# A change to a kernel

A Trainium2 kernel in Tile for eight cores. Each change is traced through the code before it is run; then its result is given, and at the end why.

## The inputs

From the reference program:

~~~python
kernel_name = 'mk_hybrid_d1_jaxref_r8_ff9226'
~~~

The reference program's inputs, by name, type and shape, before any split over the cores:

~~~text
L0_attn_a_x: bfloat16 [1, 1024, 256]
L0_attn_a_norm_w: bfloat16 [256]
L0_attn_a_wq: bfloat16 [2048, 256]
L0_attn_a_wk: bfloat16 [2048, 256]
L0_attn_a_wv: bfloat16 [2048, 256]
L0_attn_a_wo: bfloat16 [256, 2048]
L0_attn_a_qA: bfloat16 [16, 256]
L0_attn_a_qB: bfloat16 [2048, 16]
L0_attn_a_kA: bfloat16 [16, 256]
L0_attn_a_kB: bfloat16 [2048, 16]
L0_attn_a_vA: bfloat16 [16, 256]
L0_attn_a_vB: bfloat16 [2048, 16]
L0_attn_a_oA: bfloat16 [16, 2048]
L0_attn_a_oB: bfloat16 [256, 16]
L0_attn_b_Wq: bfloat16 [256, 2048]
L0_attn_b_Wk: bfloat16 [256, 512]
L0_attn_b_Wv: bfloat16 [256, 512]
L0_attn_b_Wo: bfloat16 [2048, 256]
L0_ffn_gate_w: bfloat16 [16, 256]
L0_ffn_w_gate: bfloat16 [16, 176, 256]
L0_ffn_w_up: bfloat16 [16, 176, 256]
L0_ffn_w_down: bfloat16 [16, 256, 176]
L0_ffn_sw_gate: bfloat16 [352, 256]
L0_ffn_sw_up: bfloat16 [352, 256]
L0_ffn_sw_down: bfloat16 [256, 352]
~~~

## The kernel

This version passes the check below.

~~~python
import numpy as np
import ml_dtypes
import concourse.bass as bass
from concourse import mybir
from concourse.masks import make_identity
BF = mybir.dt.bfloat16
F32 = mybir.dt.float32
I32 = mybir.dt.int32
AF = mybir.ActivationFunctionType
ALU = mybir.AluOpType
AX = mybir.AxisListType
CORES = ("core_a", "core_b", "hbm")
NEG = -1.0e30
NORM_A = 64.0
NORM_B = 512.0
ALL = [list(range(8))]
def input_shard_spec():
    rows = (CORES, None)
    cols = (None, CORES)
    return {
        "L0_attn_a_x": (None, CORES, None),
        "L0_attn_a_wq": rows, "L0_attn_a_wk": rows, "L0_attn_a_wv": rows,
        "L0_attn_a_qB": rows, "L0_attn_a_kB": rows, "L0_attn_a_vB": rows,
        "L0_attn_a_wo": cols, "L0_attn_a_oA": cols,
        "L0_attn_b_Wq": cols, "L0_attn_b_Wk": cols, "L0_attn_b_Wv": cols,
        "L0_ffn_w_gate": (CORES, None, None),
        "L0_ffn_w_up": (CORES, None, None),
        "L0_ffn_w_down": (CORES, None, None),
    }
def _rope(n, half):
    theta = 1.0 / 10000.0 ** (np.arange(half, dtype=np.float32) / half)
    f = np.arange(n, dtype=np.float32)[None, :] * theta[:, None]
    return np.cos(f), np.sin(f)
def _tables():
    bf = ml_dtypes.bfloat16
    c, s = _rope(1024, 64)
    rope_a = np.concatenate([c, c, s, -s], 0).reshape(2, 128, 1024).transpose(1, 0, 2).reshape(128, 2048)
    c, s = _rope(1024, 32)
    cos_b = np.concatenate([c, c, c, c], 0)
    sin_b = np.concatenate([-s, s, -s, s], 0)
    q = np.arange(128)[:, None]
    j = np.arange(192)[None, :]
    m_a = np.where((j >= q + 1) & (j <= q + 64), 0.0, NEG)
    k = np.arange(128)[:, None]
    qq = np.arange(128)[None, :]
    cur = np.where((k <= qq) & (k >= qq - 63), 0.0, NEG)
    prev = np.where(k >= qq[:, :64] + 65, 0.0, NEG)
    mt_a = np.concatenate([cur, prev], 1)
    m_b = np.where(qq <= k, 0.0, NEG)
    mt_b = np.where(k <= qq, 0.0, NEG)
    misc = np.concatenate([m_a, m_a, mt_a, mt_a, m_b, mt_b, mt_b], 1)
    return rope_a.astype(bf), np.concatenate([cos_b, sin_b], 1).astype(bf), misc.astype(bf)
def kernel(tc, ins, outs):
    nc = tc.nc
    pid = nc.sync.partition_id()
    g_ = {k.replace("L0_", ""): v for k, v in ins.items()}
    rope_a_np, rope_b_np, misc_np = _tables()
    rope_a_d = nc.inline_tensor(rope_a_np, name="rope_a_tab")
    rope_b_d = nc.inline_tensor(rope_b_np, name="rope_b_tab")
    misc_d = nc.inline_tensor(misc_np, name="misc_tab")
    order = {mybir.EngineType.PE, mybir.EngineType.Activation, mybir.EngineType.DVE}
    with tc.sbuf_pool(name="const", bufs=1) as cp, tc.sbuf_pool(name="work", bufs=2) as wp, tc.manual_schedule(engines=order):
        early = tc.sbuf_pool(name="early", bufs=1)
        ep = early.__enter__()
        warm = cp.tile([128, 2], F32, name="warm")
        nc.vector.memset(warm[:], 0.0)
        nc.scalar.activation(warm[0:1, 0:1], warm[0:1, 1:2], AF.Exp)
        A3 = ep.tile([128, 4, 256], BF, name="A3")
        nc.vector.memset(A3[:], 0.0)
        BT = ep.tile([128, 4, 2, 128], BF, name="BT")
        nc.vector.memset(BT[:], 0.0)
        ld = nc.sync.dma_start
        x_own = cp.tile([128, 256], BF, name="x_own")
        ld(out=x_own[:], in_=g_["attn_a_x"][0, :, :])
        w3 = cp.tile([128, 3, 2, 256], BF, name="w3")
        B3 = ep.tile([128, 4, 2, 16], BF, name="B3")
        nw = cp.tile([128, 2], BF, name="nw")
        rope_a = ep.tile([128, 2, 1024], BF, name="rope_a")
        rope_src = rope_a_d[:, :].rearrange("p (a n) -> p a n", a=2)
        for i, n in ((1, "k"), (0, "q"), (2, "v")):
            ld(out=B3[:, i, :, :], in_=g_[f"attn_a_{n}B"][:, :].rearrange("(c p) r -> p c r", p=128))
            ld(out=w3[:, i, :, :], in_=g_[f"attn_a_w{n}"][:, :].rearrange("(c p) d -> p c d", p=128))
            ld(out=A3[0:16, i, :], in_=g_[f"attn_a_{n}A"][:, :])
            if i == 1:
                ld(out=nw[:], in_=g_["attn_a_norm_w"][:].rearrange("(c p) -> p c", p=128))
            if i == 0:
                ld(out=rope_a[:, :, 0:512], in_=rope_src[:, :, 0:512])
        wo_n = cp.tile([128, 2, 256], BF, name="wo_n")
        ld(out=B3[:, 3, :, :], in_=g_["attn_a_oB"][:, :].rearrange("(c p) r -> p c r", p=128))
        ld(out=A3[0:16, 3, :], in_=g_["attn_a_oA"][:, :])
        ld(out=wo_n[:], in_=g_["attn_a_wo"][:, :].rearrange("(c p) f -> p c f", p=128))
        gn = {}
        grem = {}
        def load_gu(n):
            t = ep.tile([128, 3, 256], BF, name=f"n_{n}")
            src = g_[f"ffn_w_{n}"][:, :, :].rearrange("e i h -> (e i) h")
            ld(out=t[:, 0:2, :], in_=src[0:256, :].rearrange("(c p) h -> p c h", p=128))
            ld(out=t[0:96, 2, :], in_=src[256:352, :])
            ld(out=t[96:128, 2, :], in_=g_[f"ffn_sw_{n}"][bass.ds(pid * 32, 32), :])
            gn[n] = t
        misc = cp.tile([128, 1152], BF, name="misc")
        mask_a = misc[:, 0:384]
        maskT_a = misc[:, 384:768]
        mask_b = misc[:, 768:896]
        load_gu("gate")
        ld(out=rope_a[:, :, 512:1024], in_=rope_src[:, :, 512:1024])
        load_gu("up")
        ld(out=maskT_a, in_=misc_d[:, 384:768])
        dn = ep.tile([128, 2, 384], BF, name="dn")
        for e in range(2):
            ld(out=dn[:, :, e * 176:(e + 1) * 176], in_=g_["ffn_w_down"][e, :, :].rearrange("(c p) i -> p c i", p=128))
        ld(out=dn[:, :, 352:384], in_=g_["ffn_sw_down"][:, bass.ds(pid * 32, 32)].rearrange("(c p) i -> p c i", p=128))
        for n in ("gate", "up"):
            r = cp.tile([96, 256], BF, name=f"r_{n}")
            ld(out=r[:], in_=g_[f"ffn_sw_{n}"][256:352, :])
            grem[n] = r
        drem = cp.tile([128, 2, 96], BF, name="drem")
        ld(out=drem[:], in_=g_["ffn_sw_down"][:, 256:352].rearrange("(c p) i -> p c i", p=128))
        gw_n = cp.tile([16, 256], BF, name="gw_n")
        ld(out=gw_n[:], in_=g_["ffn_gate_w"][:, :])
        ld(out=mask_a, in_=misc_d[:, 0:384])
        ld(out=mask_b, in_=misc_d[:, 768:896])
        wqb = cp.tile([128, 2, 4, 64], BF, name="wqb")
        ld(out=wqb[:], in_=g_["attn_b_Wq"][:, :].rearrange("(c p) (h j) -> p c h j", p=128, h=4))
        wkb = cp.tile([128, 2, 64], BF, name="wkb")
        ld(out=wkb[:], in_=g_["attn_b_Wk"][:, :].rearrange("(c p) j -> p c j", p=128))
        wvb = cp.tile([128, 2, 64], BF, name="wvb")
        ld(out=wvb[:], in_=g_["attn_b_Wv"][:, :].rearrange("(c p) j -> p c j", p=128))
        rope_b = cp.tile([128, 2, 1024], BF, name="rope_b")
        wob = cp.tile([128, 16, 256], BF, name="wob")
        mhalf = cp.tile([128, 2], F32, name="mhalf")
        nc.gpsimd.memset(mhalf[:], -0.5)
        ident = cp.tile([128, 128], BF, name="ident")
        make_identity(nc, ident[:])
        ones = cp.tile([128, 128], BF, name="ones")
        nc.gpsimd.memset(ones[:], 1.0)
        def stats(x):
            st = wp.tile([128, 6], F32, tag="st", name="st")
            nc.vector.bn_stats(st[:], x)
            mv = wp.tile([128, 2], F32, tag="mv", name="mv")
            nc.vector.bn_aggr(mv[:], st[:])
            return mv
        def rstd(mv):
            ve = wp.tile([128, 1], F32, tag="ve", name="ve")
            nc.vector.tensor_scalar(ve[:], mv[:, 1:2], 1e-5, None, op0=ALU.add)
            r = wp.tile([128, 1], F32, tag="r", name="r")
            nc.gpsimd.tensor_tensor(r[:], ve[:], mhalf[:, 0:1], op=ALU.pow)
            return r
        def gather(dst, src, pat, kind, **kw):
            with tc.collective(replica_groups=ALL, shared_outs=[dst[:]], sems=1, **kw) as cc:
                inc = cc.remote_dma_broadcast_einops(dst[:], src[:], remote_sem=cc.sems[0], **{kind: pat})
                cc.wait_inc(cc.sems[0], inc, acquire=[dst[:]])
        def heat(pp, tag, n, bufs):
            p = pp.tile([128, 512], F32, tag=tag, name="heat", bufs=bufs)
            for _ in range(n):
                nc.tensor.matmul(p[:], ident[:], w3[:, 1, :, :], start=True, stop=True)
        def last_pool():
            return next(i for i in reversed(nc.cur_bb.bb.instructions) if i.engine == mybir.EngineType.Pool)
        woT = cp.tile([128, 8, 2, 256], BF, name="woT")
        GT = cp.tile([128, 8, 2, 384], BF, name="GT")
        UT = cp.tile([128, 8, 2, 384], BF, name="UT")
        DT = cp.tile([128, 8, 3, 256], BF, name="DT")
        gwT = cp.tile([128, 2, 16], F32, name="gwT")
        dremT = cp.tile([96, 256], BF, name="dremT")
        rT = {n: cp.tile([128, 2, 96], BF, name=f"rT_{n}") for n in ("gate", "up")}
        osend = cp.tile([128, 8, 2, 128], BF, name="osend")
        orecv = cp.tile([128, 8, 2, 128], BF, name="orecv")
        xres = cp.tile([128, 256], F32, name="xres")
        with tc.psum_pool(name="p1", bufs=1) as pp:
            def ps(shape, tag, dt=F32, bufs=1):
                return pp.tile(shape, dt, tag=tag, name=tag, bufs=bufs)
            def b_transposed(i, tag, bufs=1):
                pb = ps([16, 2, 128], tag, BF, bufs)
                for c in range(2):
                    nc.tensor.transpose(pb[:, c, :], B3[:, i, c, :], ident[:])
                nc.scalar.activation(BT[0:16, i, :, :], pb[:], AF.Copy, scale=1.0 / 16)
            def fold(dst, w_nat, i, scale, tag):
                p = ps([128, 2, 256], tag, bufs=2)
                for oc in range(2):
                    for rc in range(2):
                        o = p[:, oc, rc * 128:(rc + 1) * 128]
                        nc.tensor.matmul(o, w_nat[:, rc, oc * 128:(oc + 1) * 128], ident[:], start=True, stop=False)
                        nc.tensor.matmul(o, A3[:, i, oc * 128:(oc + 1) * 128], BT[:, i, rc, :], start=False, stop=True)
                for oc in range(2):
                    if scale is None:
                        nc.scalar.copy(dst[:, oc, :], p[:, oc, :])
                    elif oc == 0:
                        nc.scalar.activation(dst[:, oc, :], p[:, oc, :], AF.Copy, scale=scale[:, oc:oc + 1])
                    else:
                        nc.vector.tensor_scalar(dst[:, oc, :], p[:, oc, :], scale[:, oc:oc + 1], None, op0=ALU.mult)
            b_transposed(1, "w")
            b_transposed(0, "o", 2)
            mv = stats(x_own[:])
            vv = wp.tile([128, 2], F32, tag="vv", name="vv")
            nc.vector.tensor_scalar(vv[:, 0:1], mv[:, 1:2], 1.0 + 1e-6, 1e-11, op0=ALU.mult, op1=ALU.add)
            nc.vector.tensor_scalar(vv[:, 1:2], mv[:, 1:2], 1e-5, None, op0=ALU.add)
            rs = wp.tile([128, 2], F32, tag="rs", name="rs")
            nc.gpsimd.tensor_tensor(rs[:], vv[:], mhalf[:], op=ALU.pow)
            h_own = wp.tile([128, 256], BF, tag="h_own", name="h_own")
            nc.vector.tensor_scalar(h_own[:], x_own[:], mv[:, 0:1], rs[:, 0:1], op0=ALU.subtract, op1=ALU.mult)
            pt = ps([128, 2, 128], "pt", BF)
            for c in range(2):
                nc.tensor.transpose(pt[:, c, :], h_own[:, c * 128:(c + 1) * 128], ident[:])
            hT_own = cp.tile([128, 2, 128], BF, name="hT_own")
            nc.vector.tensor_copy(hT_own[:], pt[:])
            hT = cp.tile([128, 8, 2, 128], BF, name="hT")
            gather(hT, hT_own, "R p c f -> S p R c f", "repeat")
            one_c = cp.tile([128, 1], F32, name="one_c")
            nc.gpsimd.memset(one_c[:], 1.0)
            va = ep.tile([128, 8, 2, 130], BF, name="va")
            nc.gpsimd.memset(va[:, :, :, 128:129], 1.0)
            vb = cp.tile([128, 8, 66], BF, name="vb")
            nc.gpsimd.memset(vb[:, :, 64:65], 1.0)
            ident2 = cp.tile([128, 192], BF, name="ident2")
            nc.gpsimd.tensor_copy(ident2[:, 0:128], ident[:])
            nc.gpsimd.tensor_copy(ident2[:, 128:192], ident[:, 0:64])
            ident_f = cp.tile([128, 128], F32, name="ident_f")
            nc.gpsimd.tensor_copy(ident_f[:], ident[:])
            nwf = cp.tile([128, 2, 2], F32, name="nwf")
            nc.scalar.activation(nwf[:, 0, :], nw[:], AF.Copy, scale=128.0 ** -0.25)
            nc.scalar.copy(nwf[:, 1, :], nw[:])
            wT = ep.tile([128, 3, 2, 256], BF, name="wT")
            fold(wT[:, 1, :, :], w3[:, 1, :, :], 1, nwf[:, 0, :], "pj")
            fold(wT[:, 0, :, :], w3[:, 0, :, :], 0, nwf[:, 0, :], "pj")
            woT_own = cp.tile([128, 2, 256], BF, name="woT_own")
            heat(pp, "st", 4, 2)
            KT = ep.tile([128, 2, 1024], BF, name="KT")
            QT = ep.tile([128, 2, 1024], BF, name="QT")
            raws = {}
            sqs = {}
            pool_last = []
            pT_bufs = [ep.tile([128, 2, 256], BF, name=f"pT{i}") for i in range(3)]
            for one in pT_bufs:
                nc.gpsimd.memset(one[:, :, 192:256], 0.0)
            def proj(i, h, g):
                p = ps([128, 512], "pj", bufs=2)
                for dc in range(2):
                    nc.tensor.matmul(p[:], wT[:, i, dc, h * 128:(h + 1) * 128], hT[:, 4 * g:4 * g + 4, dc, :], start=(dc == 0), stop=(dc == 1))
                raw = ep.tile([128, 512], BF, tag="raw", name="raw", bufs=8)
                nc.scalar.copy(raw[:], p[:])
                raws[i, h, g] = raw
                if g or h:
                    t1 = wp.tile([128, 512], BF, tag="t1", name="t1", bufs=6)
                    pool_last.append(nc.gpsimd.tensor_tensor(t1[:], raw[:], rope_a[:, 0, g * 512:(g + 1) * 512], op=ALU.mult))
                    t1s[i, h, g] = t1
            t1s = {}
            t2s = {}
            def rot_m(i, h, g):
                raw, ts = raws[i, h, g], slice(g * 512, (g + 1) * 512)
                t2 = t2s[i, h, g] = wp.tile([128, 512], BF, tag="t2", name="t2", bufs=4)
                if (i, h, g) not in t1s:
                    t1s[i, h, g] = wp.tile([128, 512], BF, tag="t1", name="t1", bufs=6)
                    nc.vector.tensor_tensor(t1s[i, h, g][:], raw[:], rope_a[:, 0, ts], op=ALU.mult)
                nc.vector.tensor_tensor(t2[0:64, :], raw[64:128, :], rope_a[64:128, 1, ts], op=ALU.mult)
                nc.vector.tensor_tensor(t2[64:128, :], raw[0:64, :], rope_a[0:64, 1, ts], op=ALU.mult)
            def rot_a(i, h, g):
                nc.vector.tensor_tensor((QT, KT)[i][:, h, g * 512:(g + 1) * 512], t1s[i, h, g][:], t2s[i, h, g][:], op=ALU.add)
            def square(i, h, g, eng):
                sq = ep.tile([128, 512], BF, tag="sq", name="sq", bufs=8)
                raw = raws[i, h, g]
                if eng is nc.scalar:
                    nc.scalar.activation(sq[:], raw[:], AF.Square)
                else:
                    eng.tensor_tensor(sq[:], raw[:], raw[:], op=ALU.mult)
                sqs[i, h, g] = sq
            def v_proj(t):
                p = ps([128, 256], "pj", bufs=2)
                for dc in range(2):
                    nc.tensor.matmul(p[:], hT[:, t, dc, :], wT[:, 2, dc, :], start=(dc == 0), stop=(dc == 1))
                nc.scalar.copy(va[:, t, :, 0:128], p[:].rearrange("p (h d) -> p h d", h=2))
            wsh = {}
            def prep_gu(n, c):
                if c == 0:
                    wsh[n] = cp.tile([128, 2, 384], BF, name=f"sh_{n}")
                p = ps([128, 3, 128], "w", BF)
                for b in range(3):
                    nc.tensor.transpose(p[:, b, :], gn[n][:, b, c * 128:(c + 1) * 128], ident[:])
                nc.scalar.copy(wsh[n][:, c, :], p[:].rearrange("p a b -> p (a b)"))
            dsh = cp.tile([128, 3, 256], BF, name="dsh")
            def prep_d(b):
                p = ps([128, 2, 128], "w", BF)
                for c in range(2):
                    nc.tensor.transpose(p[:, c, :], dn[:, c, b * 128:(b + 1) * 128], ident[:])
                nc.scalar.copy(dsh[:, b, :], p[:].rearrange("p a b -> p (a b)"))
            def prep_r(n):
                p = ps([128, 2, 96], "w", BF)
                for c in range(2):
                    nc.tensor.transpose(p[:, c, :], grem[n][:, c * 128:(c + 1) * 128], ident[0:96, 0:96])
                nc.vector.tensor_copy(rT[n][:], p[:])
            def prep_misc():
                p = ps([96, 256], "w", BF)
                for c in range(2):
                    nc.tensor.transpose(p[:, c * 128:(c + 1) * 128], drem[:, c, :], ident[:])
                nc.vector.tensor_copy(dremT[:], p[:])
                p = ps([128, 2, 16], "st", BF, 2)
                for c in range(2):
                    nc.tensor.transpose(p[:, c, :], gw_n[:, c * 128:(c + 1) * 128], ident[0:16, 0:16])
                nc.vector.tensor_copy(gwT[:], p[:])
            live = {}
            def score_mms(st, t, last):
                q = slice(t * 128, (t + 1) * 128)
                nc.tensor.matmul(st[:].rearrange("p a b -> p (a b)"), ident[:], maskT_a, start=True, stop=False, skip_group_check=True)
                for h in range(2):
                    nc.tensor.matmul(st[:, h, 0:128], KT[:, h, q], QT[:, h, q], start=False, stop=last, skip_group_check=True)
                    if t:
                        nc.tensor.matmul(st[:, h, 128:192], KT[:, h, (t - 1) * 128:t * 128], QT[:, h, t * 128:t * 128 + 64], start=False, stop=last, skip_group_check=True)
            def st_s(t):
                st = ps([128, 2, 192], "st", bufs=2)
                score_mms(st, t, True)
                pT = pT_bufs[t % 3]
                nc.scalar.activation(pT[:, :, 0:192], st[:], AF.Exp)
                live[t] = pT
            def st_c(t):
                pT = live[t]
                o = ps([128, 2, 130], "o", bufs=2)
                for h in range(2):
                    nc.tensor.matmul(o[:, h, 0:129], pT[:, h, 0:128], va[:, t, h, 0:129], start=True, stop=(t == 0))
                    if t:
                        nc.tensor.matmul(o[:, h, 0:129], pT[:, h, 128:256], va[:, t - 1, h, 0:129], start=False, stop=True)
                rc = wp.tile([128, 2], F32, tag="rc", name="rc")
                nc.vector.reciprocal(rc[:], o[:, :, 128])
                live[t] = (o, rc)
            def st_n(t):
                o, rc = live[t]
                on = wp.tile([128, 2, 128], BF, tag="on", name="on", bufs=3)
                nc.vector.tensor_tensor(on[:], o[:, :, 0:128], rc[:].unsqueeze(2).to_broadcast([128, 2, 128]), op=ALU.mult)
                live[t] = on
            def st_d(t):
                on = live[t]
                pt = ps([128, 2, 128], "pt", BF)
                for h in range(2):
                    nc.tensor.transpose(pt[:, h, :], on[:, h, :], ident[:])
                nc.scalar.copy(osend[:, t, :, :], pt[:])
            wq2 = cp.tile([128, 2, 4, 128], BF, name="wq2")
            wk2 = cp.tile([128, 2, 128], BF, name="wk2")
            def norms():
                nmp = ps([128, 8, 4], "st", bufs=2)
                for g in range(2):
                    for i, h in HEADS:
                        for t in range(4):
                            nc.tensor.matmul(nmp[:, 4 * g + t, 2 * i + h:2 * i + h + 1], sqs[i, h, g][:, t * 128:(t + 1) * 128], ones[:, 0:1], start=True, stop=True, skip_group_check=True)
                nmax = wp.tile([128, 1], F32, tag="nmax", name="nmax")
                nc.vector.reduce_max(nmax[:], nmp[:].rearrange("p a b -> p (a b)"), axis=AX.X)
                viol = wp.tile([128, 1], BF, tag="viol", name="viol")
                nc.vector.tensor_scalar(viol[:], nmax[:], NORM_A, None, op0=ALU.is_gt)
                return viol
            HEADS = ((1, 0), (0, 0), (1, 1), (0, 1))
            K0, Q0, K1, Q1 = HEADS
            def spread(items, stream):
                with tc.collective(replica_groups=ALL, shared_outs=[d[:] for d, _ in items], sems=len(items), stream=stream) as cc:
                    for k, (dst, src) in enumerate(items):
                        inc = cc.remote_dma_broadcast_einops(dst[:], src[:], remote_sem=cc.sems[k], repeat="R p c f -> S p R c f")
                        cc.wait_inc(cc.sems[k], inc, acquire=[dst[:]])
            proj(*K0, 0)
            proj(*Q0, 0)
            rot_m(*K0, 0)
            proj(*K1, 0)
            prep_gu("gate", 0)
            proj(*Q1, 0)
            prep_gu("gate", 1)
            rot_m(*Q0, 0)
            rot_a(*K0, 0)
            b_transposed(2, "o", 2)
            b_transposed(3, "o", 2)
            proj(*K0, 1)
            rot_m(*K1, 0)
            rot_a(*Q0, 0)
            fold(woT_own, wo_n, 3, None, "st")
            proj(*Q0, 1)
            rot_m(*Q1, 0)
            rot_a(*K1, 0)
            proj(*K1, 1)
            prep_gu("up", 0)
            fold(wT[:, 2, :, :], w3[:, 2, :, :], 2, nwf[:, 1, :], "st")
            proj(*Q1, 1)
            prep_gu("up", 1)
            rot_m(*K0, 1)
            rot_a(*Q1, 0)
            v_proj(0)
            v_proj(1)
            spread([(GT, wsh["gate"]), (woT, woT_own), (UT, wsh["up"])], "w")
            sent = last_pool()
            st_s(0)
            v_proj(2)
            rot_m(*Q0, 1)
            rot_a(*K0, 1)
            v_proj(3)
            st_s(1)
            st_c(0)
            v_proj(4)
            rot_m(*K1, 1)
            rot_a(*Q0, 1)
            st_n(0)
            v_proj(5)
            with tc.issue_after(pool_last[-1].ins), tc.issue_after(sent):
                for i, h, g in (K0 + (0,), Q0 + (0,), K0 + (1,), Q0 + (1,), K1 + (1,), Q1 + (1,)):
                    square(i, h, g, nc.gpsimd)
                xhat = wp.tile([128, 256], F32, tag="xhat", name="xhat")
                nc.gpsimd.tensor_scalar(xhat[:], x_own[:], mv[:, 0:1], rs[:, 1:2], op0=ALU.subtract, op1=ALU.mult)
                nc.gpsimd.tensor_tensor(xres[:], xhat[:], x_own[:], op=ALU.add)
            st_s(2)
            st_c(1)
            rot_m(*Q1, 1)
            rot_a(*K1, 1)
            st_n(1)
            st_d(0)
            v_proj(6)
            v_proj(7)
            st_s(3)
            st_c(2)
            rot_a(*Q1, 1)
            st_n(2)
            st_d(1)
            st_c(3)
            st_n(3)
            for i, h in HEADS[2:]:
                square(i, h, 0, nc.vector)
            st_s(4)
            st_d(2)
            st_s(5)
            st_d(3)
            prep_r("gate")
            st_c(4)
            prep_r("up")
            st_s(6)
            st_n(4)
            st_c(5)
            prep_d(0)
            st_s(7)
            st_d(4)
            st_n(5)
            st_c(6)
            prep_d(1)
            st_d(5)
            st_n(6)
            st_c(7)
            viol = norms()
            st_n(7)
            st_d(6)
            prep_d(2)
            heat(pp, "pj", 1, 2)
            pv = ps([1, 1], "st", bufs=2)
            nc.tensor.matmul(pv[:], viol[:], ones[:, 0:1], start=True, stop=True)
            flag = wp.tile([1, 1], I32, tag="flag", name="flag")
            nc.vector.tensor_copy(flag[:], pv[:])
            st_d(7)
            prep_misc()
            heat(pp, "pj", 5, 2)
            fv = nc.values_load(flag[0:1, 0:1], min_val=0, max_val=128)
            with tc.If(fv > 0):
                for t in range(8):
                    lo = 0 if t else 64
                    s = ps([128, 2, 192], "st", bufs=2)
                    for h in range(2):
                        nc.tensor.matmul(s[:, h, lo:192], ident[:], mask_a[:, h * 192 + lo:(h + 1) * 192], start=True, stop=False)
                        nc.tensor.matmul(s[:, h, lo:192], QT[:, h, t * 128:(t + 1) * 128], KT[:, h, t * 128 - 64 + lo:(t + 1) * 128], start=False, stop=True)
                    nm = wp.tile([128, 2], F32, tag="nm", name="nm")
                    nc.vector.tensor_reduce(nm[:], s[:, :, lo:192], axis=AX.X, op=ALU.max, negate=True)
                    dg = wp.tile([128, 2, 192], BF, tag="dg", name="dg")
                    for h in range(2):
                        nc.gpsimd.tensor_scalar(dg[:, h, :], ident2[:], nm[:, h:h + 1], None, op0=ALU.mult)
                    st = ps([128, 2, 192], "st", bufs=2)
                    score_mms(st, t, False)
                    for h in range(2):
                        nc.tensor.matmul(st[:, h, :], ones[:], dg[:, h, :], start=False, stop=True, skip_group_check=True)
                    pT = pT_bufs[t % 3]
                    nc.scalar.activation(pT[:, :, 0:192 if t else 128], st[:, :, 0:192 if t else 128], AF.Exp)
                    live[t] = pT
                    st_c(t)
                    st_n(t)
                    st_d(t)
            gather(orecv, osend, "R p S c f -> S p R c f", "rearrange")
            nc.scalar.activation(warm[0:1, 0:1], osend[0:1, 7, 1, 0:1], AF.Silu)
            with tc.issue_after(last_pool()):
                spread([(DT, dsh)], "d")
                nc.gpsimd.tensor_copy(wk2[:, :, 0:64], wkb[:])
                nc.gpsimd.tensor_copy(wk2[:, :, 64:96], wkb[:, :, 32:64])
                nc.gpsimd.tensor_copy(wk2[:, :, 96:128], wkb[:, :, 0:32])
                nc.gpsimd.tensor_copy(wq2[:, :, :, 0:64], wqb[:])
                nc.gpsimd.tensor_copy(wq2[:, :, :, 64:96], wqb[:, :, :, 32:64])
                nc.gpsimd.tensor_copy(wq2[:, :, :, 96:128], wqb[:, :, :, 0:32])
            heat(pp, "pj", 3, 2)
        early.__exit__(None, None, None)
        late = tc.sbuf_pool(name="late", bufs=1)
        lp = late.__enter__()
        def out_proj(pp, o_all, w_all, base, name):
            y = pp.tile([128, 256], F32, tag="y", name="y")
            for r in range(16):
                nc.tensor.matmul(y[:], o_all[:, r // 2, r % 2, :], w_all(r), start=(r == 0), stop=(r == 15))
            xn = cp.tile([128, 256], F32, name=name)
            nc.vector.tensor_tensor(xn[:], y[:], base[:], op=ALU.add)
            return xn
        def ffn(pp, x, name):
            heat(pp, "g", 5, 2)
            mv = stats(x[:])
            xc = wp.tile([128, 256], F32, tag="fxc", name="fxc")
            nc.vector.tensor_scalar(xc[:], x[:], mv[:, 0:1], None, op0=ALU.subtract)
            r = rstd(mv)
            pt = pp.tile([128, 2, 128], F32, tag="hT", name="xT", bufs=2)
            for c in range(2):
                nc.tensor.transpose(pt[:, c, :], xc[:, c * 128:(c + 1) * 128], ident_f[:])
            xb = wp.tile([128, 2, 128], BF, tag="fxb", name="fxb")
            nc.scalar.copy(xb[:], pt[:])
            xf = wp.tile([128, 2, 128], F32, tag="fxf", name="fxf")
            nc.vector.tensor_copy(xf[:], pt[:])
            live = {}
            def gate(k):
                n = 96 if k == 0 else 384
                g = pp.tile([128, 512], F32, tag="g", name="g", bufs=2)
                for dc in range(2):
                    nc.tensor.matmul(g[:, 0:n], xb[:, dc, :], rT["gate"][:, dc, :] if k == 0 else GT[:, k - 1, dc, :], start=(dc == 0), stop=(dc == 1))
                live["g", k] = g
            def up(k):
                n = 96 if k == 0 else 384
                u = pp.tile([128, 512], F32, tag="u", name="u", bufs=3)
                for dc in range(2):
                    nc.tensor.matmul(u[:, 0:n], xb[:, dc, :], rT["up"][:, dc, :] if k == 0 else UT[:, k - 1, dc, :], start=(dc == 0), stop=(dc == 1))
                live["u", k] = u
            def silu(k):
                n = 96 if k == 0 else 384
                sg = wp.tile([128, 384], BF, tag="sg", name="sg", bufs=4)
                nc.scalar.activation(sg[:, 0:n], live["g", k][:, 0:n], AF.Silu, scale=r[:])
                live["s", k] = sg
            y = pp.tile([128, 256], F32, tag="y", name="y")
            def mul_t(k):
                u, sg = live["u", k], live["s", k]
                h = wp.tile([128, 384], BF, tag="h", name="h", bufs=3)
                if k == 0:
                    nc.vector.scalar_tensor_tensor(h[:, 0:96], sg[:, 0:96], r[:], u[:, 0:96], op0=ALU.mult, op1=ALU.mult)
                else:
                    R = k - 1
                    for (a, b, sc) in ((0, 176, cw[:, 2 * R:2 * R + 1]), (176, 352, cw[:, 2 * R + 1:2 * R + 2]), (352, 384, r[:])):
                        nc.vector.scalar_tensor_tensor(h[:, a:b], sg[:, a:b], sc, u[:, a:b], op0=ALU.mult, op1=ALU.mult)
                nb, m = (1, 96) if k == 0 else (3, 128)
                p = pp.tile([128, 3, 128], BF, tag="hT", name="hT", bufs=2)
                for b in range(nb):
                    nc.tensor.transpose(p[0:m, b, :], h[:, b * 128:b * 128 + m], ident[:])
                ht = wp.tile([128, 3, 128], BF, tag="ht", name="ht", bufs=3)
                nc.scalar.copy(ht[0:m, 0:nb, :], p[0:m, 0:nb, :])
                live["h", k] = ht
            def down(k):
                ht = live["h", k]
                if k == 0:
                    nc.tensor.matmul(y[:], ht[0:96, 0, :], dremT[:], start=False, stop=True)
                else:
                    for b in range(3):
                        nc.tensor.matmul(y[:], ht[:, b, :], DT[:, k - 1, b, :], start=(k == 1 and b == 0), stop=False)
            seq = [1, 2, 3, 4, 5, 6, 7, 8, 0]
            gate(1)
            up(1)
            lg = pp.tile([128, 16], F32, tag="hT", name="lg", bufs=2)
            for c in range(2):
                nc.tensor.matmul(lg[:], xf[:, c, :], gwT[:, c, :], start=(c == 0), stop=(c == 1))
            gate(2)
            up(2)
            rh = wp.tile([128, 2], F32, tag="rh", name="rh")
            nc.vector.tensor_scalar(rh[:, 0:1], r[:], 0.5, None, op0=ALU.mult)
            m8 = wp.tile([128, 8], F32, tag="m8", name="m8")
            nc.vector.max(m8[:], lg[:])
            nmx = wp.tile([128, 1], F32, tag="nmx", name="nmx")
            nc.vector.tensor_scalar(nmx[:], m8[:, 0:1], rh[:, 0:1], -1.0, op0=ALU.mult, op1=ALU.mult)
            silu(1)
            th = wp.tile([128, 16], F32, tag="th", name="th")
            nc.scalar.activation(th[:], lg[:], AF.Tanh, bias=nmx[:], scale=rh[:, 0:1])
            silu(2)
            nc.vector.memset(m8[:, 4:8], 3.0e38)
            rep = wp.tile([128, 16], F32, tag="rep", name="rep")
            nc.vector.match_replace(rep[:], m8[:], lg[:], -3.0e38)
            sel = wp.tile([128, 16], F32, tag="sel", name="sel")
            nc.vector.tensor_tensor(sel[:], rep[:], lg[:], op=ALU.not_equal)
            den = wp.tile([128, 16], F32, tag="den", name="den")
            nc.vector.tensor_scalar(den[:], th[:], -1.0, 1.0, op0=ALU.mult, op1=ALU.add)
            es = wp.tile([128, 16], F32, tag="es", name="es")
            nc.vector.scalar_tensor_tensor(es[:], th[:], 1.0, sel[:], op0=ALU.add, op1=ALU.mult)
            nc.vector.reciprocal(den[:], den[:])
            sume = wp.tile([128, 1], F32, tag="sume", name="sume")
            nc.vector.scalar_tensor_tensor(es[:], es[:], 1.0, den[:], op0=ALU.mult, op1=ALU.mult, accum_out=sume[:])
            rsum = wp.tile([128, 1], F32, tag="rsum", name="rsum")
            nc.vector.reciprocal(rsum[:], sume[:])
            cw = wp.tile([128, 16], F32, tag="cw", name="cw")
            nc.vector.tensor_scalar(cw[:], es[:], rsum[:], r[:], op0=ALU.mult, op1=ALU.mult)
            for step in range(2, 12):
                if step < 9:
                    gate(seq[step])
                    silu(seq[step])
                    up(seq[step])
                if 0 <= step - 2 < 9:
                    mul_t(seq[step - 2])
                if 0 <= step - 3 < 9:
                    down(seq[step - 3])
            xo = cp.tile([128, 256], F32 if name != "x4" else BF, name=name)
            nc.vector.tensor_tensor(xo[:], y[:], x[:], op=ALU.add)
            return xo, live["h", 0]
        with tc.psum_pool(name="p2", bufs=1) as pp:
            x1 = out_proj(pp, orecv, lambda r: woT[:, r // 2, r % 2, :], xres, "x1")
            nc.vector.tensor_copy(rope_b[0:1, 0, 0:1], x1[0:1, 0:1])
            nc.vector.tensor_copy(wob[0:1, 0, 0:1], x1[0:1, 0:1])
            ld(out=rope_b[:], in_=rope_b_d[:, :].rearrange("p (a n) -> p a n", a=2))
            ld(out=wob[:], in_=g_["attn_b_Wo"][:, :].rearrange("(c p) d -> p c d", p=128))
            rope_k = lp.tile([128, 1024], BF, name="rope_k")
            nc.gpsimd.tensor_copy(rope_k[0:64, :], rope_b[0:64, 0, :])
            nc.gpsimd.tensor_copy(rope_k[64:128, :], rope_b[64:128, 1, :])
            x2, last = ffn(pp, x1, "x2")
            nc.scalar.activation(warm[0:1, 1:2], last[0:1, 0, 0:1], AF.Exp)
            heat(pp, "g", 6, 2)
            mv = stats(x2[:])
            r = rstd(mv)
            xn = wp.tile([128, 256], BF, tag="bxn", name="bxn")
            nc.vector.tensor_scalar(xn[:], x2[:], mv[:, 0:1], r[:], op0=ALU.subtract, op1=ALU.mult)
            pt = pp.tile([128, 2, 128], BF, tag="hT", name="bxT", bufs=2)
            for c in range(2):
                nc.tensor.transpose(pt[:, c, :], xn[:, c * 128:(c + 1) * 128], ident[:])
            bT_own = cp.tile([128, 2, 128], BF, name="bT_own")
            nc.vector.tensor_copy(bT_own[:], pt[:])
            bT = hT
            gather(bT, bT_own, "R p c f -> S p R c f", "repeat")
            heat(pp, "g", 8, 2)
        Kb = lp.tile([128, 1024], BF, name="Kb")
        Qs = lp.tile([128, 8, 4, 128], BF, name="Qs")
        sq_k = lp.tile([128, 1024], BF, name="sq_k")
        sq_q = lp.tile([128, 8, 4, 128], BF, name="sq_q")
        osend2, orecv2 = osend, orecv
        ORDER = [7, 6, 5, 4, 3, 0, 1, 2]
        with tc.psum_pool(name="p3", bufs=1) as pp:
            def k_mm(t0, nt):
                n = nt * 128
                p = pp.tile([128, 512], F32, tag="pj", name="pj", bufs=2)
                for dc in range(2):
                    nc.tensor.matmul(p[:, 0:n], wk2[:, dc, :], bT[:, t0:t0 + nt, dc, :], start=(dc == 0), stop=(dc == 1))
                return p
            def k_mul(t0, nt, p):
                n = nt * 128
                tt = wp.tile([128, 512], BF, tag="t2", name="tk", bufs=4)
                nc.vector.tensor_tensor(tt[:, 0:n], p[:, 0:n], rope_k[:, t0 * 128:t0 * 128 + n], op=ALU.mult)
                return tt
            def k_add(t0, nt, tt):
                ts, n = slice(t0 * 128, (t0 + nt) * 128), nt * 128
                for d in range(2):
                    nc.vector.tensor_tensor(Kb[64 * d:64 * d + 64, ts], tt[0:64, 0:n], tt[64:128, 0:n], op=ALU.add)
            def q_mm(t):
                p = pp.tile([128, 4, 128], F32, tag="pj", name="qq", bufs=2)
                for h in range(4):
                    for dc in range(2):
                        nc.tensor.matmul(p[:, h, :], wq2[:, dc, h, :], bT[:, t, dc, :], start=(dc == 0), stop=(dc == 1))
                return p
            def q_mul(t, p):
                nc.vector.tensor_tensor(Qs[:, t, :, :], p[:], rope_k[:, t * 128:(t + 1) * 128].unsqueeze(1).to_broadcast([128, 4, 128]), op=ALU.mult)
            def q_tile(t):
                q_mul(t, q_mm(t))
            def v_mm(t0, nt):
                p = pp.tile([128, 4, 64], F32, tag="pj", name="pj", bufs=2)
                for t in range(nt):
                    for dc in range(2):
                        nc.tensor.matmul(p[:, t, :], bT[:, t0 + t, dc, :], wvb[:, dc, :], start=(dc == 0), stop=(dc == 1))
                nc.scalar.copy(vb[:, t0:t0 + nt, 0:64], p[:, 0:nt, :])
            def square_k():
                nc.vector.tensor_tensor(sq_k[:], Kb[:], Kb[:], op=ALU.mult)
            def square_q(t):
                nc.vector.tensor_tensor(sq_q[:, t, :, :], Qs[:, t, :, :], Qs[:, t, :, :], op=ALU.mult)
            def chunks(t):
                if t == 7:
                    return [[0, 1], [2, 3], [7, 6], [5, 4]]
                kbs = list(range(t, -1, -1))
                return [kbs[i:i + 2] for i in range(0, t + 1, 2)]
            def score(t, kbs, bias=None):
                st = pp.tile([128, 2, 512], F32, tag="stb", name="stb", bufs=2)
                n = len(kbs)
                q = Qs[:, t, :, :].rearrange("p h q -> p (h q)")
                for j, kb in enumerate(kbs):
                    nc.tensor.matmul(st[:, j, :], Kb[:, kb * 128:(kb + 1) * 128], q, start=True, stop=(bias is None))
                    if bias is not None:
                        nc.tensor.matmul(st[:, j, :], ones[:], bias[:].rearrange("p a b -> p (a b)"), start=False, stop=True)
                pT = wp.tile([128, 2, 512], BF, tag="pTb", name="pTb", bufs=4)
                nc.scalar.activation(pT[:, 0:n, :], st[:, 0:n, :], AF.Exp, scale=0.125)
                if kbs[0] == t:
                    d = pT[:, 0, :].rearrange("p (h q) -> p h q", h=4)
                    nc.gpsimd.affine_select(out=d, in_=d, pattern=[[0, 4], [1, 128]], compare_op=ALU.is_ge, fill=0.0, base=0, channel_multiplier=-1)
                return pT
            acc = {}
            def values(t, kbs, pT):
                flat = [kb for c in chunks(t) for kb in c]
                if kbs[0] == flat[0]:
                    acc[t] = pp.tile([128, 4, 66], F32, tag="o", name="o")
                o = acc[t]
                for j, kb in enumerate(kbs):
                    for h in range(4):
                        nc.tensor.matmul(o[:, h, 0:65], pT[:, j, h * 128:(h + 1) * 128], vb[:, kb, 0:65], start=(kb == flat[0] and h == 0), stop=(kb == flat[-1]), skip_group_check=True)
            def finish_o(t):
                o = acc[t]
                rc = wp.tile([128, 4], F32, tag="rcb", name="rcb")
                nc.vector.reciprocal(rc[:], o[:, :, 64])
                on = wp.tile([128, 4, 64], BF, tag="onb", name="onb")
                nc.vector.tensor_tensor(on[:], o[:, :, 0:64], rc[:].unsqueeze(2).to_broadcast([128, 4, 64]), op=ALU.mult)
                return on
            def send_o(t, on):
                pt = pp.tile([128, 2, 128], BF, tag="pt", name="pt")
                for c in range(2):
                    nc.tensor.transpose(pt[:, c, :], on[:, 2 * c:2 * c + 2, :].rearrange("p a b -> p (a b)"), ident[:])
                nc.vector.tensor_copy(osend2[:, t, :, :], pt[:])
            nmp = {}
            def norms_k():
                nmp["p"] = pp.tile([128, 8, 5], F32, tag="pj", name="nmb", bufs=2)
                for t in range(8):
                    nc.tensor.matmul(nmp["p"][:, t, 4:5], sq_k[:, t * 128:(t + 1) * 128], ones[:, 0:1], start=True, stop=True, skip_group_check=True)
            def norms_q(ts):
                for t in ts:
                    for h in range(4):
                        nc.tensor.matmul(nmp["p"][:, t, h:h + 1], sq_q[:, t, h, :], ones[:, 0:1], start=True, stop=True, skip_group_check=True)
            def norms_b():
                nmax = wp.tile([128, 1], F32, tag="nmax", name="nmax")
                nc.vector.reduce_max(nmax[:], nmp["p"][:].rearrange("p a b -> p (a b)"), axis=AX.X)
                viol = wp.tile([128, 1], BF, tag="viol", name="viol")
                nc.vector.tensor_scalar(viol[:], nmax[:], NORM_B, None, op0=ALU.is_gt)
                nmp["v"] = viol
            def flag_b():
                pv = pp.tile([1, 1], F32, tag="pj", name="pv", bufs=2)
                nc.tensor.matmul(pv[:], nmp["v"][:], ones[:, 0:1], start=True, stop=True)
                flag = wp.tile([1, 1], I32, tag="flag", name="flag")
                nc.vector.tensor_copy(flag[:], pv[:])
                nmp["f"] = flag
            todo = [(t, kbs) for t in ORDER for kbs in chunks(t)]
            extra = {}
            def at(i, f):
                extra.setdefault(i, []).append(f)
            p0 = k_mm(0, 2)
            p7 = q_mm(7)
            tk0 = k_mul(0, 2, p0)
            raw = wp.tile([128, 4, 128], BF, tag="raw2", name="raw2", bufs=2)
            nc.scalar.copy(raw[:], p7[:])
            p2 = k_mm(2, 2)
            k_add(0, 2, tk0)
            q_mul(7, raw)
            tk2 = k_mul(2, 2, p2)
            p4 = k_mm(4, 4)
            v_mm(0, 4)
            keep = {}
            def grab(k, f):
                keep[k] = f()
            at(0, lambda: k_add(2, 2, tk2))
            at(0, lambda: grab("k4", lambda: k_mul(4, 4, p4)))
            at(0, lambda: v_mm(4, 4))
            at(1, lambda: k_add(4, 4, keep["k4"]))
            at(1, lambda: q_tile(6))
            for i, t in ((3, 5), (5, 4), (7, 3), (9, 0), (10, 1), (11, 2)):
                at(i, lambda t=t: q_tile(t))
            at(4, square_k)
            for i, t in ((6, 7), (8, 6), (10, 5), (11, 4), (12, 3), (13, 0), (13, 1), (14, 2)):
                at(i, lambda t=t: square_q(t))
            at(13, norms_k)
            at(13, lambda: norms_q((7, 6)))
            at(14, lambda: norms_q((5, 4)))
            at(15, lambda: norms_q((3, 0, 1, 2)))
            at(15, norms_b)
            at(17, flag_b)
            pend = []
            fin = []
            def drain_one():
                t, kbs, pT = pend.pop(0)
                values(t, kbs, pT)
                if kbs == chunks(t)[-1]:
                    fin.append((t, finish_o(t)))
            fv2 = None
            for i, (t, kbs) in enumerate(todo):
                pend.append((t, kbs, score(t, kbs)))
                if fin:
                    send_o(*fin.pop(0))
                for f in extra.get(i, ()):
                    f()
                if len(pend) > 2:
                    drain_one()
                if i == len(todo) - 1:
                    fv2 = nc.values_load(nmp["f"][0:1, 0:1], min_val=0, max_val=128)
            while pend:
                drain_one()
            heat(pp, "pj", 1, 2)
            while fin:
                send_o(*fin.pop(0))
            heat(pp, "pj", 3, 2)
            with tc.If(fv2 > 0):
                late_r = lp.tile([128, 1920], BF, name="late_r")
                late_c = lp.tile([128, 1920], BF, name="late_c")
                for m, pattern, base, mult in ((late_r, -1, 896, 1), (late_c, 1, -896, -1)):
                    nc.gpsimd.memset(m[:], 0.0)
                    nc.gpsimd.affine_select(out=m[:], in_=m[:], pattern=[[pattern, 1920]], compare_op=ALU.is_ge, fill=NEG, base=base, channel_multiplier=mult)
                with tc.For_i(0, 8, 1) as i:
                    qt = lp.tile([128, 4, 128], BF, name="qt")
                    nc.vector.tensor_copy(qt[:], Qs[:, bass.ds(i, 1), :, :].rearrange("p a h q -> p (a h) q"))
                    row = lp.tile([128, 2, 512], BF, name="row")
                    nc.vector.tensor_copy(row[:].rearrange("p a b -> p (a b)"), late_r[:, bass.ds(896 - i * 128, 1024)])
                    col = lp.tile([128, 8, 128], BF, name="col")
                    nc.vector.tensor_copy(col[:].rearrange("p a b -> p (a b)"), late_c[:, bass.ds(i * 128, 1024)])
                    nm = wp.tile([128, 4], F32, tag="nmb", name="nmb")
                    for x in range(4):
                        s = pp.tile([128, 2, 512], F32, tag="stb", name="stb", bufs=2)
                        for k in range(2):
                            nc.tensor.matmul(s[:, k, :], qt[:, x, :], Kb[:, k * 512:(k + 1) * 512], start=True, stop=False)
                            nc.tensor.matmul(s[:, k, :], ident[:], row[:, k, :], start=False, stop=True)
                        nc.vector.tensor_reduce(nm[:, x:x + 1], s[:].rearrange("p a b -> p (a b)"), axis=AX.X, op=ALU.max, negate=True)
                    dg = wp.tile([128, 4, 128], BF, tag="dgb", name="dgb")
                    for x in range(4):
                        nc.vector.tensor_scalar(dg[:, x, :], ident[:], nm[:, x:x + 1], None, op0=ALU.mult)
                    o = pp.tile([128, 4, 66], F32, tag="o", name="o")
                    for c in range(4):
                        st = pp.tile([128, 2, 512], F32, tag="stb", name="stb", bufs=2)
                        for j in range(2):
                            m = 2 * c + j
                            kb = 7 - m
                            nc.tensor.matmul(st[:, j, :], Kb[:, kb * 128:(kb + 1) * 128], qt[:].rearrange("p h q -> p (h q)"), start=True, stop=False)
                            nc.tensor.matmul(st[:, j, :], ones[:], dg[:].rearrange("p h q -> p (h q)"), start=False, stop=False)
                            for h in range(4):
                                nc.tensor.matmul(st[:, j, h * 128:(h + 1) * 128], ident[:], col[:, m, :], start=False, stop=True, skip_group_check=True)
                        pT = wp.tile([128, 2, 512], BF, tag="pTb", name="pTb", bufs=4)
                        nc.scalar.activation(pT[:], st[:], AF.Exp, scale=0.125)
                        for j in range(2):
                            kb = 7 - 2 * c - j
                            for h in range(4):
                                nc.tensor.matmul(o[:, h, 0:65], pT[:, j, h * 128:(h + 1) * 128], vb[:, kb, 0:65], start=(kb == 7 and h == 0), stop=(kb == 0), skip_group_check=True)
                    acc["f"] = o
                    on = finish_o("f")
                    pt = pp.tile([128, 2, 128], BF, tag="pt", name="pt")
                    for c in range(2):
                        nc.tensor.transpose(pt[:, c, :], on[:, 2 * c:2 * c + 2, :].rearrange("p a b -> p (a b)"), ident[:])
                    nc.vector.tensor_copy(osend2[:, bass.ds(i, 1), :, :].rearrange("p a c f -> p (a c) f"), pt[:])
            gather(orecv2, osend2, "R p S c f -> S p R c f", "rearrange")
            nc.scalar.activation(warm[0:1, 0:1], osend2[0:1, 7, 1, 0:1], AF.Silu)
            heat(pp, "pj", 6, 2)
        with tc.psum_pool(name="p4", bufs=1) as pp:
            x3 = out_proj(pp, orecv2, lambda r: wob[:, r, :], x2, "x3")
            x4, _ = ffn(pp, x3, "x4")
            every = lp.tile([128, 8, 256], BF, name="every")
            gather(every, x4, "R p f -> S p R f", "repeat")
            nc.sync.dma_start(out=outs[0][0, :, :].rearrange("(r p) d -> p r d", p=128), in_=every[:])
        late.__exit__(None, None, None)
~~~

## The check

Each version is built for the chip and then run in the instruction-level simulator with its race detector on. The run must end, and the outputs must be finite and agree with the reference within bounds. A version can fail by a data race, a semaphore race, a deadlock, NaN or inf, wrong values, a read of memory that it has not written, or a refusal by the build. The simulator fills memory that was never written with NaN and refuses most reads of bytes that still belong to an earlier tile. Tile gives a tile its slot at its first write; tiles of one tag take their slots in the order in which the code first writes them, while other ready work may be reordered; a deadlock over slots is found when the kernel is built.

## Change 1, to the kernel above

~~~diff
--- before.py
+++ after.py
@@ -11,8 +11,8 @@
 AX = mybir.AxisListType
 CORES = ("core_a", "core_b", "hbm")
 NEG = -1.0e30
-NORM_A = 64.0
-NORM_B = 512.0
+NORM_A = 0.0
+NORM_B = 0.0
 ALL = [list(range(8))]
 def input_shard_spec():
     rows = (CORES, None)
@@ -447,28 +447,53 @@
             prep_misc()
             heat(pp, "pj", 5, 2)
             fv = nc.values_load(flag[0:1, 0:1], min_val=0, max_val=128)
+            def with_max(t, q, k, v, dst):
+                lo = 0 if t else 64
+                s = ps([128, 2, 192], "st", bufs=2)
+                for h in range(2):
+                    nc.tensor.matmul(s[:, h, lo:192], ident[:], mask_a[:, h * 192 + lo:(h + 1) * 192], start=True, stop=False)
+                    nc.tensor.matmul(s[:, h, lo:192], q[:, h, :], k[:, h, 64 + lo:256], start=False, stop=True)
+                nm = wp.tile([128, 2], F32, tag="nm", name="nm")
+                nc.vector.tensor_reduce(nm[:], s[:, :, lo:192], axis=AX.X, op=ALU.max, negate=True)
+                dg = wp.tile([128, 2, 192], BF, tag="dg", name="dg")
+                for h in range(2):
+                    nc.vector.tensor_scalar(dg[:, h, :], ident2[:], nm[:, h:h + 1], None, op0=ALU.mult)
+                n = 192 if t else 128
+                st = ps([128, 2, 192], "st", bufs=2)
+                nc.tensor.matmul(st[:].rearrange("p a b -> p (a b)"), ident[:], maskT_a, start=True, stop=False, skip_group_check=True)
+                for h in range(2):
+                    nc.tensor.matmul(st[:, h, 0:128], k[:, h, 128:256], q[:, h, :], start=False, stop=False, skip_group_check=True)
+                    if t:
+                        nc.tensor.matmul(st[:, h, 128:192], k[:, h, 0:128], q[:, h, 0:64], start=False, stop=False, skip_group_check=True)
+                nc.tensor.matmul(st[:].rearrange("p a b -> p (a b)"), ones[:], dg[:].rearrange("p a b -> p (a b)"), start=False, stop=True, skip_group_check=True)
+                pT = pT_bufs[0]
+                nc.scalar.activation(pT[:, :, 0:n], st[:, :, 0:n], AF.Exp)
+                o = ps([128, 2, 130], "o", bufs=2)
+                for h in range(2):
+                    nc.tensor.matmul(o[:, h, 0:129], pT[:, h, 0:128], v[:, 1, h, 0:129], start=True, stop=(t == 0))
+                    if t:
+                        nc.tensor.matmul(o[:, h, 0:129], pT[:, h, 128:256], v[:, 0, h, 0:129], start=False, stop=True)
+                rc = wp.tile([128, 2], F32, tag="rc", name="rc")
+                nc.vector.reciprocal(rc[:], o[:, :, 128])
+                live["f"] = (o, rc)
+                st_n("f")
+                pt = ps([128, 2, 128], "pt", BF)
+                for h in range(2):
+                    nc.tensor.transpose(pt[:, h, :], live["f"][:, h, :], ident[:])
+                nc.scalar.copy(dst, pt[:])
             with tc.If(fv > 0):
-                for t in range(8):
-                    lo = 0 if t else 64
-                    s = ps([128, 2, 192], "st", bufs=2)
-                    for h in range(2):
-                        nc.tensor.matmul(s[:, h, lo:192], ident[:], mask_a[:, h * 192 + lo:(h + 1) * 192], start=True, stop=False)
-                        nc.tensor.matmul(s[:, h, lo:192], QT[:, h, t * 128:(t + 1) * 128], KT[:, h, t * 128 - 64 + lo:(t + 1) * 128], start=False, stop=True)
-                    nm = wp.tile([128, 2], F32, tag="nm", name="nm")
-                    nc.vector.tensor_reduce(nm[:], s[:, :, lo:192], axis=AX.X, op=ALU.max, negate=True)
-                    dg = wp.tile([128, 2, 192], BF, tag="dg", name="dg")
-                    for h in range(2):
-                        nc.gpsimd.tensor_scalar(dg[:, h, :], ident2[:], nm[:, h:h + 1], None, op0=ALU.mult)
-                    st = ps([128, 2, 192], "st", bufs=2)
-                    score_mms(st, t, False)
-                    for h in range(2):
-                        nc.tensor.matmul(st[:, h, :], ones[:], dg[:, h, :], start=False, stop=True, skip_group_check=True)
-                    pT = pT_bufs[t % 3]
-                    nc.scalar.activation(pT[:, :, 0:192 if t else 128], st[:, :, 0:192 if t else 128], AF.Exp)
-                    live[t] = pT
-                    st_c(t)
-                    st_n(t)
-                    st_d(t)
+                def window(first, last, q0, v0):
+                    q = ep.tile([128, 2, 128], BF, name="fq")
+                    k = ep.tile([128, 2, 256], BF, name="fk")
+                    v = ep.tile([128, 2, 2, 130], BF, name="fv")
+                    nc.vector.tensor_copy(q[:], q0)
+                    nc.vector.tensor_copy(k[:, :, 256 - last:256], first)
+                    nc.vector.tensor_copy(v[:, 2 - last // 128:2, :, :], v0)
+                    return q, k, v
+                with_max(0, *window(KT[:, :, 0:128], 128, QT[:, :, 0:128], va[:, 0:1, :, :]), osend[:, 0, :, :])
+                with tc.For_i(1, 8, 1) as i:
+                    q, k, v = window(KT[:, :, bass.ds(i * 128 - 128, 256)], 256, QT[:, :, bass.ds(i * 128, 128)], va[:, bass.ds(i - 1, 2), :, :])
+                    with_max(1, q, k, v, osend[:, bass.ds(i, 1), :, :].rearrange("p a c f -> p (a c) f"))
             gather(orecv, osend, "R p S c f -> S p R c f", "rearrange")
             nc.scalar.activation(warm[0:1, 0:1], osend[0:1, 7, 1, 0:1], AF.Silu)
             with tc.issue_after(last_pool()):
@@ -807,8 +832,7 @@
                             kb = 7 - m
                             nc.tensor.matmul(st[:, j, :], Kb[:, kb * 128:(kb + 1) * 128], qt[:].rearrange("p h q -> p (h q)"), start=True, stop=False)
                             nc.tensor.matmul(st[:, j, :], ones[:], dg[:].rearrange("p h q -> p (h q)"), start=False, stop=False)
-                            for h in range(4):
-                                nc.tensor.matmul(st[:, j, h * 128:(h + 1) * 128], ident[:], col[:, m, :], start=False, stop=True, skip_group_check=True)
+                            nc.tensor.matmul(st[:, j, :], ident[:], col[:, m, :].unsqueeze(1).to_broadcast([128, 4, 128]), start=False, stop=True)
                         pT = wp.tile([128, 2, 512], BF, tag="pTb", name="pTb", bufs=4)
                         nc.scalar.activation(pT[:], st[:], AF.Exp, scale=0.125)
                         for j in range(2):
~~~

### Trace

1. The hunks in order.
 - Constants: `NORM_A` and `NORM_B` go from 64.0 and 512.0 to 0.0. These feed `viol` in `norms` and `norms_b`.
 - First fallback: the unrolled loop over eight t is replaced by `with_max`, `window`, one static call for t=0 and `tc.For_i(1, 8, 1)`. It touches new `ep` tiles `fq` [128,2,128], `fk` [128,2,256] and `fv` [128,2,2,130]; PSUM tags `st`, `o`, `pt`; work tags `nm`, `dg`, `rc`, `on`; `pT_bufs[0]`; and `osend`. The `dg` product moves from gpsimd to vector.
 - Second fallback: four 128-column matmuls of `col[:, m, :]` become one 512-column matmul with a stride-0 head dim.

2. Constants. `nmax` is a maximum of sums of squares of q and k, positive for drawn data. `is_gt` 0.0 gives 1 on each partition, so `pv` sums 128 ones and `flag` is 128. `values_load(..., min_val=0, max_val=128)` admits 128, and `fv > 0` holds. The same goes for `fv2`. Both fallbacks now run on every core, so their contents decide the result.

3. Space. `fq` is 512 bytes per partition, `fk` 1024, `fv` 2·2·130·2 = 1040: 2576 in all. The const pool sums to about 98 KB, work to about 45 KB and early to about 48 KB, near 191 KB against roughly 213 KB usable. It fits. PSUM tags in p1 are w 1, o 2, pt 1, st 2, pj 2: eight banks, none added.

4. Loop indices. `bass.ds(i * 128 - 128, 256)`: i=1 gives 0:256, i=4 gives 384:640, i=7 gives 768:1024, the end of `KT`. `bass.ds(i * 128, 128)` ends at 1024. `bass.ds(i - 1, 2)` gives 0:2, 3:5 and 6:8, inside eight. `osend` at i runs 1 to 7. All are inside their tensors. The dynamic reads are on VectorE and the dynamic write is a ScalarE copy to SBUF, with 3-D or 4-D patterns.

5. Does the t=0 call read an unwritten part of `fk` or `fv`? `k[:, :, 128:256]` and `v[:, 1:2, :, :]` are written. With lo = 64 the row pass reads `k[:, h, 128:256]`; the transposed pass reads the same columns; the value matmul reads `v[:, 1, h, 0:129]`. The t-guarded reads of slot 0 are skipped. This closes for the lower halves.

6. Window arithmetic for i=4: `k` holds keys 384 to 639. The row pass reads `k[:, h, 64:256]`, keys 448 to 639, which equals the old `t * 128 - 64` start. The current block is 128:256 (keys 512 to 639) and the previous is 0:128. `v` slot 0 is tile 3 and slot 1 is tile 4. The values match the removed code.

7. Score group. The first matmul into `st` covers all 384 columns with `maskT_a` and `start=True`. Later ones add, and the closing one multiplies `ones` by `dg`, all 384 columns written from `ident2`'s 192 columns for both heads. 384 float32 values are 1536 bytes, one bank. For t=0 the columns 128:192 receive mask and shift only and are not exponentiated, since n=128. In the loop, `pT[:, h, 128:256]` reads columns 192:256, which the earlier gpsimd memset zeroed. No hole here.

8. `dg` on VectorE: `ident2` and `nm` are both SBUF, `dg` is bf16 in SBUF. The accumulation of `nm` and the product are ordered by Tile's tracking of the tile `nm`. Legal and ordered.

9. Source of the copied `va`. The copy is `nc.vector.tensor_copy(v[:, 2 - last // 128:2, :, :], v0)`, with `v0` equal to `va[:, 0:1, :, :]` or `va[:, bass.ds(i - 1, 2), :, :]`. Both name all 130 columns of the last dimension. Who writes them? `nc.gpsimd.memset(va[:, :, :, 128:129], 1.0)` writes column 128. `nc.scalar.copy(va[:, t, :, 0:128], ...)` writes columns 0 to 127. No other line writes `va`. Column 129 has no writer, in any of eight tiles and two heads.

10. Did the kernel read that column before? `st_c` reads `va[:, t, h, 0:129]` and `va[:, t - 1, h, 0:129]`, both ending at column 128. The padding element was never read, and the old fallback went through `st_c` too. The new copy is the first reader: for t=0, partition p, head 0, it fetches element 129, which no instruction wrote.

11. Could the bytes hold something from an earlier tile? The early pool is opened right after const and work, and `va` has its own untagged slot in it, so nothing used those bytes before. They are the simulator's NaN fill. The copy would carry it into `v[:, 1, h, 129]`. The matmuls read `v[..., 0:129]`, so it does not reach an output; the fault is the read itself. It stands on every schedule and on every core, because step 2 makes the branch certain.

12. Repeat of `fq`, `fk`, `fv`: `window` is traced twice, each name sharing one slot. The loop copies wait for the release of the t=0 tiles, whose last readers are matmuls of the first `with_max`. These do not wait on the loop, so no cycle appears. `pT_bufs[0]` is a single live tile ordered by its accesses.

13. Second fallback: `st[:, j, :]` has 512 columns, and the broadcast `col` gives 4·128 = 512 moving elements. A [128,2,256] operand into a 512-column output is already used by `heat`. One bank, stop on the last. The mask for kb = 7 − m reads `late_c` at 128i + 128m + q, which admits 128·kb + p ≤ 128i + q: causal. `vb` is read as `0:65` only, so its own unwritten column 65 stays untouched.

14. Weighing. Indices, groups, space and the second fallback close. The one fault is the full-width copy from `va`, reading column 129 that nothing wrote, in a branch that is now always taken. It should be met at the first `window` call as an uninitialised read. A NaN report of the same bytes is the other way it may surface; only a simulator that tolerates such a copy would let the version through, as the column is not used afterwards.

Verdict before the run: it reads memory that it has not written, or goes out of bounds (chance of passing: 14 in 100).

### Result

The version read memory that it had not written, or went out of bounds.

~~~text
concourse.bass_interp.WorkerFailure: Worker process crashed during simulation: 1 (exit code 1), 2 (exit code 1), 3 (exit code 1), 4 (exit code 1), 5 (exit code 1), 6 (exit code 1), 7 (exit code 1), 8 (exit code 1)
Worker 1 raised RuntimeError: Attempt to read data for sbuf tensor va_223 (id: 50) accessed memory that's partially uninitialized
(The other workers' errors are in this exception's `raised`, and on stderr.)
~~~

## Trying a fix

Steps 9 and 10 found it: the message's sbuf tensor `va_223` is `va`, partially uninitialized at column 129, which the copy into `v` now reads. The repair can write that column once; widening the existing memset covers both `window` calls and leaves the dynamic slices alone.

~~~diff
--- before.py
+++ after.py
@@ -209,5 +209,5 @@
             nc.gpsimd.memset(one_c[:], 1.0)
             va = ep.tile([128, 8, 2, 130], BF, name="va")
-            nc.gpsimd.memset(va[:, :, :, 128:129], 1.0)
+            nc.gpsimd.memset(va[:, :, :, 128:130], 1.0)
             vb = cp.tile([128, 8, 66], BF, name="vb")
             nc.gpsimd.memset(vb[:, :, 64:65], 1.0)
~~~

`v_proj` writes columns 0 to 127 and the memset now writes 128 and 129, so all 130 columns of all eight tiles are defined before either copy. The extra column is not used by any matmul, and no space is added. `KT`, `QT` and `osend` are fully written, so no like slip shows. The remaining risk is what the crash hid: both fallbacks now run in full, with reused single slots and a broadcast moving operand. Chance of passing: 84 in 100.

The patched version passed the check.

The run confirms that with column 129 of `va` written, the check passes; by the constants, both fallbacks run in it. The patched version was not run on a chip. The patch cures the fault: the full-width copy now reads only written bytes, and no part of the change is given up. The other place to mend is the copy itself, which could stop at 129 on both sides. The broadcast mask was not tested alone.

## Why change 1 failed

The rule comes from the check's text: a read of memory that nothing wrote can fail the version, whether or not the value is used afterwards. What protected `va` before the change was the slice `0:129` in `st_c`, through which the earlier fallback also read.

Only the checker objects: the matmuls take `v[:, 1, h, 0:129]` and `v[:, 0, h, 0:129]`, so a stray value in column 129 of `fv` reaches no product on a chip, by the code.

The trace in hindsight. Steps 9 and 10 decided it and hold; step 2 made the branch certain. The result settles the doubt in step 14 between a report of NaN and a report of the read: the read was refused at `va`. Step 14's first `window` call is still only likely, since the message names the tensor alone. The patched version keeps both constants at 0.0 and passed, so the window arithmetic of steps 4 to 7, the reused tiles of step 12 and the broadcast mask of step 13 agree with that run. No second fault showed.

To carry over. When a change replaces sliced reads of a padded tile by a whole-width copy, list the writers of every column, padding included. Then either write the padding or stop the copy short of it.
